# A change to a kernel

A Trainium2 kernel in raw Bass for eight cores. Each change is traced through the code before it is run; then its result is given, and at the end why.

## The inputs

From the reference program:

~~~python
kernel_name = 'mk_sandwich_d1_jaxref_4096_957ae6'
~~~

The reference program's inputs, by name, type and shape, before any split over the cores:

~~~text
L0_attn_u: float32 [4, 4096, 4096]
L0_attn_Lambda_ri: float32 [64, 2]
L0_attn_p_ri: float32 [64, 2]
L0_attn_q_ri: float32 [64, 2]
L0_attn_Vc_ri: float32 [64, 64, 2]
L0_attn_Ct_ri: float32 [1, 64, 2]
L0_attn_Bp: float32 [64, 1]
L0_attn_D: float32 [1]
L0_attn_log_step: float32 [1]
L0_ffn_gate_qweight: int32 [512, 11008]
L0_ffn_gate_scales: float32 [32, 11008]
L0_ffn_gate_qzeros: int32 [32, 1376]
L0_ffn_gate_g_idx: int32 [4096]
L0_ffn_up_qweight: int32 [512, 11008]
L0_ffn_up_scales: float32 [32, 11008]
L0_ffn_up_qzeros: int32 [32, 1376]
L0_ffn_up_g_idx: int32 [4096]
L0_ffn_down_qweight: int32 [1376, 4096]
L0_ffn_down_scales: float32 [86, 4096]
L0_ffn_down_qzeros: int32 [86, 512]
L0_ffn_down_g_idx: int32 [11008]
~~~

## The kernel

This version passes the check below. Parts that the changes do not touch are left out, as marked.

~~~python
import numpy as np
import ml_dtypes
import concourse.bass as bass
import concourse.mybir as mybir
from concourse.bass_utils import run_bass_kernel_spmd
F32 = mybir.dt.float32
BF16 = mybir.dt.bfloat16
U16 = mybir.dt.uint16
AF = mybir.ActivationFunctionType
ALU = mybir.AluOpType
P = 128
D = 4096
TOK = 2048
NT = TOK // P
INTER = 11008
NCH = INTER // P
EPS = 1e-5
NPL = 4
NG = 8
NBANK = 5
GB = [5, 6, 3, 4]
UB = [0, 1, 2, 7]
XSB = 7
NGRP = 22
RING = 4
NMG = 8
NKB = 11
TGW = 16384
UNITS = [(mg, kb) for mg in range(NMG) for kb in range(NKB)]
REM = [(0, 0), (2, 0), (0, 1), (2, 1), (1, 0), (1, 1)]
def inter_order():
    out = []
    for c in range(NCH):
        p = np.arange(P)
        if c < 80:
            kb, r = divmod(c, 8)
            s, h = divmod(r, 2)
            out.append(1024 * kb + 8 * p + 4 * h + s)
        else:
            third, nib = REM[c - 80]
            out.append(10240 + 2 * (128 * third + p) + nib)
    return np.concatenate(out)
def build_program():
    nc = bass.Bass("TRN2", target_bir_lowering=False)
    def dram_in(name, shape, dt):
        return nc.dram_tensor(name, list(shape), dt, kind="ExternalInput")
    x_h = dram_in("x", [TOK, D], F32)
    sp_h = dram_in("ssm", [P, 12], F32)
# ... lines 49 to 57 left out
    zq_h = {m: dram_in("zq" + m, [P, 736], U16) for m in "gu"}
    qd_h = dram_in("qwd", [NMG, NKB, P, 1024], U16)
    sd_h = dram_in("scd", [NCH, D], F32)
    zqd_h = dram_in("zqd", [P, 688], U16)
# ... lines 62 to 64 left out
    out_h = nc.dram_tensor("out", [TOK, D], F32, kind="ExternalOutput")
    x1_h = nc.dram_tensor("x1_scr", [TOK, D], F32, kind="Internal")
    kpad_h = nc.dram_tensor("kpad_scr", [4224], BF16, kind="Internal")
    zc_h = {m: nc.dram_tensor("zc_" + m, [NCH, D], U16, kind="Internal") for m in "gu"}
    zcd_h = nc.dram_tensor("zc_d", [NCH, D], U16, kind="Internal")
    hs_h = nc.dram_tensor("h_scr", [4, P, NCH, 512], BF16, kind="Internal")
    wd_h = nc.dram_tensor("wd_scr", [NMG, P, NCH, 512], BF16, kind="Internal")
    base = (nc.sbuf_base + 31) // 32 * 32
    top = nc.sbuf_top
    def sba(name, shape, dt, at):
        nbytes = int(np.prod(shape[1:])) * mybir.dt.size(dt)
        assert at % 32 == 0 and base + at + nbytes <= top, (name, at, nbytes)
        return nc.alloc_sbuf_tensor_at(name, list(shape), dt, offset=base + at)
    def run(start, end):
        cur = [start]
        def place(name, shape, dt):
            at = (cur[0] + 31) // 32 * 32
            cur[0] = at + int(np.prod(shape[1:])) * mybir.dt.size(dt)
            assert cur[0] <= end, (name, cur[0], end)
            return sba(name, shape, dt, at)
        return place
    XT = 3936
# ... lines 87 to 91 left out
    mv1, mv2, mv3, mv4 = (keep(f"mv{i}", [P, 2 * NT], F32) for i in (1, 2, 3, 4))
    nm1, nm2, nm3, nm4 = (keep(f"nm{i}", [P, NT], F32) for i in (1, 2, 3, 4))
# ... lines 94 to 98 left out
    st4 = [keep(f"st4_{i}", [P, 48], F32) for i in range(4)]
    xt = sba("xt", [P, 65536], BF16, XT)
    xps = xt[:].ap[0][0]
    def xt_ap(col, dims):
        return bass.AP(xt[:].tensor, xt[:].offset + col, [[xps, P]] + dims)
    def ubf(c):
        return xt[:, 3 * TGW + c * 512 + 256:3 * TGW + c * 512 + 384]
    def uT(c):
        return xt[:, 3 * TGW + c * 512 + 384:3 * TGW + c * 512 + 512]
    pa = run(XT, XT + 32768)
    tan = pa("tan_s", [P, 2048], F32)
    dd = pa("dd", [P, 2048], F32)
    den = pa("den", [P, 2048], F32)
    rr = pa("rr", [P, 2048], F32)
# ... lines 113 to 125 left out
    sig = pb("sig", [P, 1], F32)
    nsig = pb("nsig", [P, 1], F32)
    lam = pb("lam", [P, 2], F32)
    l2 = pb("l2", [P, 1], F32)
    sc1 = pb("sc1", [P, 1], F32)
# ... lines 131 to 165 left out
    hb = sba("hb", [P, NCH * 512], BF16, XT)
    orow = [sba(f"orow{i}", [P, D], F32, at) for i, at in
            enumerate([XT + 88064, XT + 104448, R0 + 8192, R0 + 24576])]
    xrow = [sba("xrow0", [P, D], F32, R0 + 40960), sba("xrow1", [P, D], F32, XT + 120832)]
    xlast = [sba(f"xlast{i}", [P, D], F32, XT + 16384 * i) for i in range(2)]
    ring = [sba(f"ring{i}", [P, 2048], BF16, R0 + 57344 + 4096 * i) for i in range(RING)]
    pbank = [nc.psum_tensor(f"pb{i}", [P, 512], F32).__enter__() for i in range(8)]
    def pbf(i):
        return pbank[i][:].bitcast(BF16)
    def colap(t, off, dims, rows=P):
        a = t[:]
        return bass.AP(a.tensor, a.offset + off, [[a.ap[0][0], rows]] + dims)
    def twice(t, n):
        return colap(t, 0, [[0, 2], [1, n]])
    sems = {}
    for nm in ["d_par", "d_tn0", "d_tn1", "d_tn2", "d_tn3", "d_tab", "d_id", "d_z", "d_zst", "d_kp", "d_t0", "d_t1", "d_t2", "d_t3",
               "d_x00", "d_x01", "d_x10", "d_x11", "d_x20", "d_x21",
               "d_x1s0", "d_x1s1",
               "d_g0", "d_g1", "d_u0", "d_u1", "d_wl", "d_h85", "d_wst", "d_hst",
               "d_hl0", "d_hl1", "d_hl2", "d_hl3",
               "d_r0", "d_r1", "d_r2", "d_r3", "d_xw0", "d_xw1", "d_xe0", "d_xe1",
               "p_a", "p_u", "p_conv", "p_xs", "p_g", "p_up", "p_d",
               "v_seq", "v_a", "v_dd", "v_vec", "v_rec", "v_z", "v_s1", "v_y", "v_s2", "v_x1", "v_s3",
               "v_wg", "v_wu", "v_wd", "v_h", "v_s4", "v_f",
               "a_seq", "a_a", "a_s1", "a_un", "a_uT", "a_r2", "a_nbx", "a_x1n", "a_xt",
               "a_silu", "a_ev", "a_f"]:
        sems[nm] = nc.alloc_semaphore(name=nm)
    for q in range(NGRP):
        sems[f"d_h{q}"] = nc.alloc_semaphore(name=f"d_h{q}")
    for tt in range(4):
        for q in range(4):
            sems[f"d_o{tt}_{q}"] = nc.alloc_semaphore(name=f"d_o{tt}_{q}")
    S = type("S", (), sems)
    d_x = [[S.d_x00, S.d_x01], [S.d_x10, S.d_x11], [S.d_x20, S.d_x21]]
    d_tn = [S.d_tn0, S.d_tn1, S.d_tn2, S.d_tn3]
    d_t = [S.d_t0, S.d_t1, S.d_t2, S.d_t3]
    d_x1s = [S.d_x1s0, S.d_x1s1]
    d_w = {"g": [S.d_g0, S.d_g1], "u": [S.d_u0, S.d_u1]}
    d_hl = [S.d_hl0, S.d_hl1, S.d_hl2, S.d_hl3]
    d_r = [S.d_r0, S.d_r1, S.d_r2, S.d_r3]
    d_xw = [S.d_xw0, S.d_xw1]
    d_xe = [S.d_xe0, S.d_xe1]
    d_o = [[sems[f"d_o{tt}_{q}"] for q in range(4)] for tt in range(4)]
    d_h = [sems[f"d_h{q}"] for q in range(NGRP)]
    v_w = {"g": S.v_wg, "u": S.v_wu}
    p_c = {"g": S.p_g, "u": S.p_up}
    seen = {}
    def W(eng, tag, sem, val):
        if val <= 0 or seen.get((tag, sem.name), 0) >= val:
            return
        seen[(tag, sem.name)] = val
        eng.wait_ge(sem, val)
    def n_g(t, g):
        return NG * t + NG - g
    def tg_outer(m, i):
        return (m == "g" and i == 0) or (m == "u" and i == NCH - 1)
    def n_plane(m, i, s):
        if s == NPL - 1:
            return 7 * i + 7
        return 7 * i + (4 + s if tg_outer(m, i) else 1 + s)
    def n_bank(m, i, tg):
        if tg_outer(m, i) and tg < 3:
            return 7 * i + tg + 1
        return 7 * i + 4 + tg
    def n_wgrp(M, q):
        return 25 * M + (25 if q == NGRP - 1 else q + 1)
    def n_obank(M, tt):
        return 25 * M + 22 + tt
    def extra(i):
        return 1 <= i <= 6
    def units_by(i):
        return min(len(UNITS), i + 1 + min(i, 6))
    blk = nc.Block().__enter__()
    @blk.sync
    def _(sy):
# ... lines 241 to 252 left out
        def load_x(t):
            for h in range(2):
                sy.dma_start(out=xb[t % 3][:, 2048 * h:2048 * h + 2048],
                             in_=bass.AP(x_h, t * P * D + 2048 * h, [[D, P], [1, 2048]])
                             ).then_inc(d_x[t % 3][h], 16)
# ... lines 258 to 271 left out
        def store_x1(t, h):
            sy.wait_ge(S.v_x1, 4 * t + 2 * h + 2)
            sy.dma_start(out=bass.AP(x1_h, t * P * D + 2048 * h, [[D, P], [1, 2048]]),
                         in_=xb[t % 3][:, 2048 * h:2048 * h + 2048]
                         ).then_inc(d_x1s[h], 16)
        def load_w(m, i):
            W(sy, "sy", v_w[m], NPL * (i - 1))
            ds = d_w[m][i % 2]
            sy.dma_start(out=qw[m][i % 2][:],
                         in_=bass.AP(qw_h[m], i * P * 1024, [[1024, P], [1, 1024]])
                         ).then_inc(ds, 16)
            sy.dma_start(out=sc[m][i % 2][:],
                         in_=bass.AP(sc_h[m], i * D, [[512, 8], [0, 16], [1, 512]])
                         ).then_inc(ds, 16)
            sy.dma_start(out=zz[m][i % 2][:],
                         in_=bass.AP(zc_h[m], i * D, [[512, 8], [0, 16], [1, 512]])
                         ).then_inc(ds, 16)
# ... lines 289 to 294 left out
        for m_ in range(NT):
            store_x1(m_, 0)
            store_x1(m_, 1)
            if m_ + 3 < NT:
                for h in range(2):
                    sy.wait_ge(d_x1s[h], 16 * (m_ + 1))
                sy.wait_ge(S.a_x1n, 4 * m_ + 4)
                load_x(m_ + 3)
            if m_ == NT - 3:
                sy.wait_ge(S.d_zst, 48)
                for h in range(2):
                    sy.wait_ge(d_x1s[h], 16 * (m_ + 1))
                sy.wait_ge(S.a_x1n, 4 * m_ + 4)
                load_w("g", 0)
            if m_ == NT - 2:
                for h in range(2):
                    sy.wait_ge(d_x1s[h], 16 * (m_ + 1))
                sy.wait_ge(S.a_x1n, 4 * m_ + 4)
                load_w("u", 0)
        for h in range(2):
            sy.wait_ge(d_x1s[h], 16 * NT)
        sy.wait_ge(S.a_x1n, 4 * NT)
        def load_unit(u):
            mg, kb = UNITS[u]
# ... lines 319 to 338 left out
        def store_unit(u):
            mg, kb = UNITS[u]
            n = 8 if kb < 10 else 6
            sy.wait_ge(S.v_wd, NPL * (u + 1))
            sy.dma_start(out=bass.AP(wd_h, mg * P * NCH * 512 + 8 * kb * 512,
                                     [[NCH * 512, P], [1, 512 * n]]),
                         in_=wdo[:, 0:512 * n]).then_inc(S.d_wst, 16)
        def store_h(i):
            sy.wait_ge(S.v_h, 4 * i + 4)
            sy.dma_start(out=bass.AP(hs_h, 512 * i, [[NCH * 512, P], [P * NCH * 512, 4], [1, 512]]),
                         in_=hT[:].rearrange("p (a b) -> p a b", a=4)).then_inc(S.d_hst, 16)
        def load_ring(n):
            M, q = divmod(n, NGRP)
            if n >= RING:
                W(sy, "sy", S.p_d, n_wgrp((n - RING) // NGRP, (n - RING) % NGRP))
            wide = min(4, NCH - 4 * q) * 512
            sy.dma_start(out=ring[n % RING][:, 0:wide],
                         in_=bass.AP(wd_h, (M % NMG) * P * NCH * 512 + q * 2048,
                                     [[NCH * 512, P], [1, wide]])
                         ).then_inc(d_r[n % RING], 16)
        def load_h(b, q):
            wide = min(4, NCH - 4 * q) * 512
            sy.dma_start(out=hb[:, q * 2048:q * 2048 + wide],
                         in_=bass.AP(hs_h, b * P * NCH * 512 + q * 2048,
                                     [[NCH * 512, P], [1, wide]])
                         ).then_inc(d_h[q], 16)
# ... lines 365 to 389 left out
        for tg in range(4):
            sy.wait_ge(S.v_h, 4 * (NCH - 1) + tg + 1)
            sy.dma_start(out=bass.AP(hs_h, tg * P * NCH * 512 + 512 * (NCH - 1),
                                     [[NCH * 512, P], [1, 512]]),
                         in_=hT[:, 512 * tg:512 * tg + 512]).then_inc(d_hl[tg], 16)
        nh = 0
        for n in range(RING, 4 * NMG * NGRP):
            load_ring(n)
            if n == NGRP - 2:
                for tg in range(4):
                    sy.wait_ge(d_hl[tg], 16)
                sy.dma_start(out=hb[:, 512 * (NCH - 1):512 * NCH],
                             in_=bass.AP(hs_h, 512 * (NCH - 1), [[NCH * 512, P], [1, 512]])
                             ).then_inc(S.d_h85, 16)
            b, k = divmod(n - RING + NGRP, NMG * NGRP)
            if 1 <= b <= 3 and k <= 2 * NGRP:
                while nh < min(NGRP * b, NGRP * (b - 1) + 4 * (k + 1) // 5):
                    load_h(b, nh % NGRP)
                    nh += 1
    @blk.gpsimd
    def _(g):
        for h in range(2):
            g.wait_ge(d_x1s[h], 16 * NT)
        g.wait_ge(S.p_up, 7 * NCH)
        g.wait_ge(S.v_h, 4 * NCH)
        g.wait_ge(S.d_wst, 16 * len(UNITS))
        def load_xrow(j, q):
            g.dma_start(out=xrow[j % 2][:, 1024 * q:1024 * q + 1024],
                        in_=bass.AP(x1_h, j * P * D + 1024 * q, [[D, P], [1, 1024]])
                        ).then_inc(d_xw[j % 2], 16)
        def store_out(j, q):
            g.wait_ge(S.v_f, 2 * j + q // 2 + 1)
            g.dma_start(out=bass.AP(out_h, j * P * D + 1024 * q, [[D, P], [1, 1024]]),
                        in_=orow[j % 4][:, 1024 * q:1024 * q + 1024]
                        ).then_inc(d_o[j % 4][q], 16)
        for tt in range(2):
            for q in range(4):
                g.wait_ge(S.p_d, n_wgrp(1, 8 * tt + 2 * q + 1))
                load_xrow(tt, q)
        for b in range(3):
            for tt in range(2):
                g.wait_ge(S.v_f, 2 * (4 * b + tt) + 2)
                for q in range(4):
                    g.wait_ge(S.p_d, n_wgrp(NMG * (b + 1), 8 * tt + 2 * q + 1))
                    load_xrow(4 * b + tt + 2, q)
                    if q == 3:
                        store_out(4 * b + tt, 0)
            for q in range(4):
                for tt in range(2 if q == 0 else 0, 4):
                    if q > 0:
                        g.wait_ge(S.p_d, n_wgrp(NMG * (b + 1) + q, 3 + 4 * tt))
                    store_out(4 * b + tt, q)
            for tt in range(2):
                for q in range(4):
                    g.wait_ge(S.p_d, n_wgrp(NMG * (b + 1) + 4, 8 * tt + 2 * q + 1))
                    load_xrow(4 * b + 4 + tt, q)
        for k in range(2):
            for q in range(4):
                g.wait_ge(S.p_d, n_wgrp(4 * NMG - 1, 3 + 4 * k + q))
                g.dma_start(out=xlast[k][:, 1024 * q:1024 * q + 1024],
                            in_=bass.AP(x1_h, (14 + k) * P * D + 1024 * q, [[D, P], [1, 1024]])
                            ).then_inc(d_xe[k], 16)
        for tt in range(4):
            for q in range(4):
                store_out(12 + tt, q)
        for tt in range(4):
            for q in range(4):
                g.wait_ge(d_o[tt][q], 64)
    @blk.scalar
    def _(sc_):
        seq = 0
        for p in range(4):
            sc_.dma_start(out=tan[64:128, 512 * p:512 * p + 512],
                          in_=bass.AP(tan_h, 2048 + 512 * p, [[0, 64], [1, 512]])
                          ).then_inc(d_tn[p], 16)
        sc_.wait_ge(S.d_par, 48)
        sc_.activation(out=step[:], in_=ssm[:, 10:11], func=AF.Exp).then_inc(S.a_a, 1)
        for p in range(4):
            sc_.wait_ge(S.v_dd, p + 1)
            sc_.activation(out=den[:, 512 * p:512 * p + 512], in_=dd[:, 512 * p:512 * p + 512],
                           func=AF.Square).then_inc(S.a_a, 1)
        def norm_u(t):
            nonlocal seq
            sc_.wait_ge(S.v_s1, t + 1)
            sc_.activation(out=r1[:, t:t + 1], in_=mv1[:, 2 * t + 1:2 * t + 2], func=AF.Ln,
                           bias=eps_t[:, 0:1]).then_inc(S.a_seq, 1)
            seq += 1
            sc_.wait_ge(S.a_seq, seq)
            sc_.activation(out=r1[:, t:t + 1], in_=r1[:, t:t + 1], func=AF.Exp,
                           scale=-0.5).then_inc(S.a_seq, 1)
            seq += 1
            sc_.wait_ge(S.a_seq, seq)
            sc_.mul(b1[:, t:t + 1], nm1[:, t:t + 1], r1[:, t:t + 1]).then_inc(S.a_seq, 1)
            seq += 1
            sc_.mul(s1[:, t:t + 1], ssm[:, 11:12], r1[:, t:t + 1]).then_inc(S.a_s1, 1)
            sc_.wait_ge(S.a_seq, seq)
            W(sc_, "a", S.p_u, NG * t)
            for h in (1, 0):
                sc_.activation(out=xt_ap(3 * TGW + 383 + 8192 * h, [[512, 16], [-1, 128]]),
                               in_=xb[t % 3][:, 2048 * h:2048 * h + 2048].rearrange(
                                   "p (a b) -> p a b", a=16),
                               func=AF.Identity, scale=r1[:, t:t + 1],
                               bias=b1[:, t:t + 1]).then_inc(S.a_un, 1)
        def copy_u(t, g):
            W(sc_, "a", S.p_u, n_g(t, g))
            if t > 0:
                W(sc_, "a", S.p_conv, n_g(t - 1, g))
            sc_.activation(out=xt_ap(3 * TGW + 4 * g * 512 + 384, [[512, 4], [1, 128]]),
                           in_=pbf(5 + g % 2)[:, 0:512].rearrange("p (a b) -> p a b", a=4),
                           func=AF.Identity).then_inc(S.a_uT, 1)
        def copy_x(t, s):
            sc_.wait_ge(S.p_xs, 4 * t + s + 1)
            W(sc_, "a", S.d_zst, 48)
            if t == NT - 2:
                W(sc_, "a", S.p_u, NG * NT)
            if t == NT - 1:
                W(sc_, "a", S.p_conv, NG * NT)
            sc_.activation(out=xt_ap((t // 4) * TGW + s * 512 + (t % 4) * 128,
                                     [[2048, 8], [1, 128]]),
                           in_=pbf(XSB).rearrange("p (a b) -> p a b", a=8),
                           func=AF.Identity).then_inc(S.a_xt, 1)
        def scale_y(t):
            nonlocal seq
            sc_.wait_ge(S.v_s2, t + 1)
            sc_.activation(out=r2[:, t:t + 1], in_=mv2[:, 2 * t + 1:2 * t + 2], func=AF.Ln,
                           bias=eps_t[:, 0:1]).then_inc(S.a_seq, 1)
            seq += 1
            sc_.wait_ge(S.a_seq, seq)
            sc_.activation(out=r2[:, t:t + 1], in_=r2[:, t:t + 1], func=AF.Exp,
                           scale=-0.5).then_inc(S.a_r2, 1)
            sc_.wait_ge(S.a_r2, t + 1)
            sc_.mul(nbx[:, t:t + 1], nm2[:, t:t + 1], r2[:, t:t + 1]).then_inc(S.a_nbx, 1)
        def norm_x1(t):
            nonlocal seq
            sc_.wait_ge(S.v_s3, t + 1)
            sc_.activation(out=r3[:, t:t + 1], in_=mv3[:, 2 * t + 1:2 * t + 2], func=AF.Ln,
                           bias=eps_t[:, 0:1]).then_inc(S.a_seq, 1)
            seq += 1
            sc_.wait_ge(S.a_seq, seq)
            sc_.activation(out=r3[:, t:t + 1], in_=r3[:, t:t + 1], func=AF.Exp,
                           scale=-0.5).then_inc(S.a_seq, 1)
            seq += 1
            sc_.wait_ge(S.a_seq, seq)
            sc_.mul(b3[:, t:t + 1], nm3[:, t:t + 1], r3[:, t:t + 1]).then_inc(S.a_seq, 1)
            seq += 1
            sc_.wait_ge(S.a_seq, seq)
        def part_x1(t, q):
            W(sc_, "a", S.p_xs, 4 * t + q - 1)
            sc_.activation(out=x1n[q % 2][:], in_=xb[t % 3][:, 1024 * q:1024 * q + 1024],
                           func=AF.Identity, scale=r3[:, t:t + 1],
                           bias=b3[:, t:t + 1]).then_inc(S.a_x1n, 1)
        norm_u(0)
        for g in range(NG - 1, -1, -1):
# ... lines 543 to 569 left out
            if t >= 1:
                copy_x(t - 1, 2)
            if more:
                copy_u(t + 1, 1)
            if t >= 1:
                copy_x(t - 1, 3)
            if more:
                copy_u(t + 1, 0)
        for i in range(NCH):
            for tg in range(4):
                sc_.wait_ge(S.p_g, n_bank("g", i, tg))
                W(sc_, "a", S.v_h, 4 * (i - 1) + tg + 1)
                sc_.activation(out=silu[tg][:], in_=pbank[GB[tg]][:],
                               func=AF.Silu).then_inc(S.a_silu, 1)
        for b in range(4):
            for mg in range(NMG):
                M = b * NMG + mg
                banks = GB if M % 2 == 0 else UB
                for tt in range(4):
                    sc_.wait_ge(S.p_d, n_obank(M, tt))
                    if M == 0:
                        W(sc_, "a", S.p_up, 7 * NCH)
                        for tg in range(4):
                            W(sc_, "a", d_hl[tg], 16)
                    if mg % 2 == 0:
                        W(sc_, "a", d_o[tt][mg // 2], 16 * b)
                    sc_.activation(out=orow[tt][:, 512 * mg:512 * mg + 512],
                                   in_=pbank[banks[tt]][:],
                                   func=AF.Identity).then_inc(S.a_ev, 1)
            for tt in range(4):
                j = 4 * b + tt
                sc_.wait_ge(S.v_s4, j + 1)
                sc_.activation(out=r4[:, j:j + 1], in_=mv4[:, 2 * j + 1:2 * j + 2], func=AF.Ln,
                               bias=eps_t[:, 0:1]).then_inc(S.a_seq, 1)
                seq += 1
                sc_.wait_ge(S.a_seq, seq)
                sc_.activation(out=r4[:, j:j + 1], in_=r4[:, j:j + 1], func=AF.Exp,
                               scale=-0.5).then_inc(S.a_seq, 1)
                seq += 1
                sc_.wait_ge(S.a_seq, seq)
                W(sc_, "a", S.a_nbx, j + 1)
                sc_.activation(out=c4[:, j:j + 1], in_=nm4[:, j:j + 1], func=AF.Identity,
                               scale=r4[:, j:j + 1], bias=nbx[:, j:j + 1]).then_inc(S.a_seq, 1)
                seq += 1
                sc_.wait_ge(S.a_seq, seq)
                for h in range(2):
                    half = orow[tt][:, 2048 * h:2048 * h + 2048]
                    sc_.activation(out=half, in_=half, func=AF.Identity,
                                   scale=r4[:, j:j + 1], bias=c4[:, j:j + 1]).then_inc(S.a_f, 1)
    @blk.vector
    def _(v):
        seq = 0
        def self_tick(inst):
            nonlocal seq
            inst.then_inc(S.v_seq, 1)
            seq += 1
        self_tick(v.memset(eps_t[:], EPS))
        self_tick(v.memset(vr2[:], 0.0))
        self_tick(v.memset(vd2[:], 0.0))
        v.wait_ge(S.a_a, 1)
        self_tick(v.tensor_scalar(out=sig[:], in0=step[:], scalar1=0.5, scalar2=None, op0=ALU.mult))
        self_tick(v.tensor_scalar(out=nsig[:], in0=step[:], scalar1=-0.5, scalar2=None, op0=ALU.mult))
        v.wait_ge(S.v_seq, seq)
        v.tensor_scalar(out=lam[:], in0=ssm[:, 0:2], scalar1=sig[:, 0:1], scalar2=None,
                        op0=ALU.mult).then_inc(S.v_a, 1)
        v.wait_ge(S.v_a, 1)
        for p in range(4):
            v.wait_ge(d_tn[p], 32)
            v.tensor_scalar(out=dd[:, 512 * p:512 * p + 512], in0=tan[:, 512 * p:512 * p + 512],
                            scalar1=lam[:, 1:2], scalar2=None,
                            op0=ALU.subtract).then_inc(S.v_dd, 1)
        self_tick(v.tensor_tensor(out=l2[:], in0=lam[:, 0:1], in1=lam[:, 0:1], op=ALU.mult))
        self_tick(v.tensor_tensor(out=sc1[:], in0=lam[:, 0:1], in1=nsig[:], op=ALU.mult))
        v.wait_ge(S.p_a, 1)
        self_tick(v.tensor_copy(out=ssm[:, 6:8], in_=pbank[1][:, 0:2]))
        l_re = colap(ssm, 2, [[2, 2], [0, 2]])
        l_im = colap(ssm, 3, [[2, 2], [0, 2]])
        q_re = colap(ssm, 6, [[0, 2], [2, 2]])
        q_im = colap(ssm, 7, [[0, 2], [2, 2]])
        v.wait_ge(S.v_seq, seq)
        def p22(i):
            return colap(pr4[i], 0, [[2, 2], [1, 2]])
        self_tick(v.tensor_tensor(out=p22(0), in0=l_re, in1=q_re, op=ALU.mult))
        self_tick(v.tensor_tensor(out=p22(1), in0=l_im, in1=q_im, op=ALU.mult))
        self_tick(v.tensor_tensor(out=p22(2), in0=l_re, in1=q_im, op=ALU.mult))
        self_tick(v.tensor_tensor(out=p22(3), in0=l_im, in1=q_re, op=ALU.mult))
        v.wait_ge(S.v_seq, seq)
        v_re = colap(vab, 0, [[2, 4]])
        v_im = colap(vab, 1, [[2, 4]])
        self_tick(v.tensor_tensor(out=v_re, in0=pr4[0][:], in1=pr4[1][:], op=ALU.add))
        self_tick(v.tensor_tensor(out=v_im, in0=pr4[2][:], in1=pr4[3][:], op=ALU.subtract))
        v.wait_ge(S.v_seq, seq)
        for h in range(2):
            lo, hi = 64 * h, 64 * h + 64
            self_tick(v.tensor_scalar(out=vr2[lo:hi, 8 * h:8 * h + 8], in0=vab[lo:hi, :],
                                      scalar1=sc1[lo:hi, 0:1], scalar2=None, op0=ALU.mult))
            self_tick(v.tensor_scalar(out=vd2[lo:hi, 8 * h:8 * h + 8:2], in0=vab[lo:hi, 1:8:2],
                                      scalar1=sig[lo:hi, 0:1], scalar2=None, op0=ALU.mult))
            v.tensor_scalar(out=vd2[lo:hi, 8 * h + 1:8 * h + 8:2], in0=vab[lo:hi, 0:8:2],
                            scalar1=nsig[lo:hi, 0:1], scalar2=None,
                            op0=ALU.mult).then_inc(S.v_vec, 1)
        def stats_x(t):
            for h in range(2):
                v.wait_ge(d_x[t % 3][h], 16 * (t // 3 + 1))
                for k in range(4 * h, 4 * h + 4):
                    self_tick(v.bn_stats(out=st1[t % 2][:, 6 * k:6 * k + 6],
                                         in_=xb[t % 3][:, 512 * k:512 * k + 512]))
            v.wait_ge(S.v_seq, seq)
            self_tick(v.bn_aggr(out=mv1[:, 2 * t:2 * t + 2], in_=st1[t % 2][:]))
            v.wait_ge(S.v_seq, seq)
            v.tensor_scalar(out=nm1[:, t:t + 1], in0=mv1[:, 2 * t:2 * t + 1], scalar1=-1.0,
                            scalar2=None, op0=ALU.mult).then_inc(S.v_s1, 1)
        for p in range(4):
            cut = slice(512 * p, 512 * p + 512)
            v.wait_ge(S.a_a, 2 + p)
            self_tick(v.tensor_scalar(out=den[:, cut], in0=den[:, cut], scalar1=l2[:, 0:1],
                                      scalar2=None, op0=ALU.add))
            v.wait_ge(S.v_seq, seq)
            self_tick(v.reciprocal(out=rr[:, cut], in_=den[:, cut]))
            v.wait_ge(S.v_seq, seq)
            v.tensor_tensor(out=dr[:, cut], in0=dd[:, cut], in1=rr[:, cut],
                            op=ALU.mult).then_inc(S.v_rec, 1)
        stats_x(0)
        v.wait_ge(S.p_a, 2)
        self_tick(v.tensor_copy(out=kk[:], in_=pbank[0][:, 0:256]))
        def kc(k):
            return colap(kk, k, [[8, 32]])
        tq = tab128[:, 0:32]
        v.wait_ge(S.d_tab, 32)
        v.wait_ge(S.v_seq, seq)
        self_tick(v.tensor_scalar(out=w1[:], in0=kc(6), scalar1=1.0, scalar2=None, op0=ALU.add))
        self_tick(v.tensor_tensor(out=ta[1][:], in0=kc(7), in1=kc(7), op=ALU.mult))
        self_tick(v.tensor_tensor(out=ta[2][:], in0=kc(2), in1=kc(4), op=ALU.mult))
        self_tick(v.tensor_tensor(out=ta[3][:], in0=kc(3), in1=kc(5), op=ALU.mult))
        self_tick(v.tensor_tensor(out=ta[4][:], in0=kc(2), in1=kc(5), op=ALU.mult))
        self_tick(v.tensor_tensor(out=ta[5][:], in0=kc(3), in1=kc(4), op=ALU.mult))
        v.wait_ge(S.v_seq, seq)
        self_tick(v.tensor_tensor(out=ta[0][:], in0=w1[:], in1=w1[:], op=ALU.mult))
        self_tick(v.tensor_tensor(out=ta[6][:], in0=ta[2][:], in1=ta[3][:], op=ALU.subtract))
        self_tick(v.tensor_tensor(out=ta[7][:], in0=ta[4][:], in1=ta[5][:], op=ALU.add))
        v.wait_ge(S.v_seq, seq)
        self_tick(v.tensor_tensor(out=nn[:], in0=ta[0][:], in1=ta[1][:], op=ALU.add))
        self_tick(v.tensor_tensor(out=ta[2][:], in0=ta[6][:], in1=w1[:], op=ALU.mult))
        self_tick(v.tensor_tensor(out=ta[3][:], in0=ta[7][:], in1=kc(7), op=ALU.mult))
        self_tick(v.tensor_tensor(out=ta[4][:], in0=ta[7][:], in1=w1[:], op=ALU.mult))
        self_tick(v.tensor_tensor(out=ta[5][:], in0=ta[6][:], in1=kc(7), op=ALU.mult))
        v.wait_ge(S.v_seq, seq)
        self_tick(v.reciprocal(out=rn[:], in_=nn[:]))
        self_tick(v.tensor_tensor(out=ta[0][:], in0=ta[2][:], in1=ta[3][:], op=ALU.add))
        self_tick(v.tensor_tensor(out=ta[1][:], in0=ta[4][:], in1=ta[5][:], op=ALU.subtract))
        v.wait_ge(S.v_seq, seq)
# ... lines 721 to 729 left out
        v.tensor_tensor(out=aa[0][:], in0=kr[:], in1=ta[4][:], op=ALU.subtract).then_inc(S.v_a, 1)
        v.tensor_tensor(out=aa[1][:], in0=ki[:], in1=ta[5][:], op=ALU.add).then_inc(S.v_a, 1)
        v.wait_ge(S.p_a, 3)
        self_tick(v.tensor_tensor(out=m12[:, 0:256], in0=pbank[2][0:32, 0:256],
                                  in1=tab32[:, 96:352], op=ALU.mult))
        v.tensor_tensor(out=m12[:, 256:512], in0=pbank[2][0:32, 0:256],
                        in1=tab32[:, 352:608], op=ALU.mult).then_inc(S.v_a, 1)
        v.wait_ge(S.p_a, 4)
        v.tensor_copy(out=ktb[:], in_=pbank[3][0:32, 0:P]).then_inc(S.v_a, 1)
        def unpack_z():
            v.wait_ge(S.d_z, 48)
            for m in "gu":
# ... lines 742 to 757 left out
                v.tensor_scalar(out=zu[m][:], in0=zu[m][:], scalar1=1, scalar2=None,
                                op0=ALU.add).then_inc(S.v_z, 1)
            for s in range(4):
                self_tick(v.tensor_scalar(
# ... lines 762 to 764 left out
            v.tensor_scalar(out=zud[:], in0=zud[:], scalar1=1, scalar2=None,
                            op0=ALU.add).then_inc(S.v_z, 1)
        def stats_y(t):
            v.wait_ge(S.v_seq, seq)
            self_tick(v.bn_aggr(out=mv2[:, 2 * t:2 * t + 2], in_=st2[t % 2][:]))
            v.wait_ge(S.v_seq, seq)
            v.tensor_scalar(out=nm2[:, t:t + 1], in0=mv2[:, 2 * t:2 * t + 1], scalar1=-1.0,
                            scalar2=None, op0=ALU.mult).then_inc(S.v_s2, 1)
        def make_x1(t):
            v.wait_ge(S.a_r2, t + 1)
            W(v, "v", S.a_un, 2 * t + 2)
            for q in range(4):
                cut = xb[t % 3][:, 1024 * q:1024 * q + 1024]
                v.scalar_tensor_tensor(out=cut, in0=yb[:, 1024 * q:1024 * q + 1024],
                                       scalar=r2[:, t:t + 1], in1=cut,
                                       op0=ALU.mult, op1=ALU.add).then_inc(S.v_x1, 1)
                v.wait_ge(S.v_x1, 4 * t + q + 1)
                for k in (2 * q, 2 * q + 1):
# ... lines 783 to 787 left out
            v.tensor_scalar(out=nm3[:, t:t + 1], in0=mv3[:, 2 * t:2 * t + 1], scalar1=-1.0,
                            scalar2=None, op0=ALU.mult).then_inc(S.v_s3, 1)
        def take_y(t):
            v.wait_ge(S.a_s1, t + 1)
            for g in range(NG - 1, -1, -1):
                n = n_g(t, g)
                cut = yb[:, 512 * g:512 * g + 512]
                v.wait_ge(S.p_conv, n)
                v.scalar_tensor_tensor(out=cut, in0=xb[t % 3][:, 512 * g:512 * g + 512],
                                       scalar=s1[:, t:t + 1],
                                       in1=pbank[(n - 1) % NBANK][:],
                                       op0=ALU.mult, op1=ALU.add).then_inc(S.v_y, 1)
                v.wait_ge(S.v_y, n)
                self_tick(v.bn_stats(out=st2[t % 2][:, 6 * g:6 * g + 6], in_=cut))
        def pair(t, at=0):
            return t[:, at:at + 1024].rearrange("p (a b) -> p a b", a=2)
        def unpack(out, src, s):
            self_tick(v.tensor_scalar(out=out, in0=src, scalar1=4 * s, scalar2=15,
                                      op0=ALU.logical_shift_right, op1=ALU.bitwise_and))
# ... lines 807 to 825 left out
        def deq_unit(u):
            mg, kb = UNITS[u]
            w, w16 = wdo, wdo.bitcast(U16)
            v.wait_ge(S.d_wl, sum(48 if UNITS[x][1] < 10 else 112 for x in range(u + 1)))
            W(v, "v", S.d_wst, 16 * u)
            if kb < 10:
                for s0 in (0, 2):
# ... lines 833 to 838 left out
                    for s in (s0, s0 + 1):
                        v.wait_ge(S.v_seq, seq - 1 + s - s0)
                        v.tensor_tensor(out=pair(w, 1024 * s), in0=pair(w, 1024 * s),
                                        in1=twice(sd, 512), op=ALU.mult).then_inc(S.v_wd, 1)
                return
            for s in (0, 1):
# ... lines 845 to 857 left out
            for s in (0, 1):
                v.tensor_tensor(out=w[:, 1024 * s:1024 * s + 1024],
                                in0=w[:, 1024 * s:1024 * s + 1024],
                                in1=sd[:, 0:1024], op=ALU.mult).then_inc(S.v_wd, 1)
            for s in (2, 3):
                v.tensor_tensor(out=w[:, 512 * s + 1024:512 * s + 1536],
                                in0=w[:, 512 * s + 1024:512 * s + 1536],
                                in1=sd[:, 1024:1536], op=ALU.mult).then_inc(S.v_wd, 1)
        def make_h(i):
            if i > 0:
                v.wait_ge(S.d_hst, 16 * i)
            for tg in range(4):
                v.wait_ge(S.a_silu, 4 * i + tg + 1)
                v.wait_ge(S.p_up, n_bank("u", i, tg))
                v.tensor_tensor(out=hT[:, 512 * tg:512 * tg + 512], in0=silu[tg][:],
                                in1=pbank[UB[tg]][:], op=ALU.mult).then_inc(S.v_h, 1)
        for t in range(NT + 1):
            if t >= 1:
# ... lines 876 to 883 left out
                deq("g", 0)
            if t < NT:
                take_y(t)
        deq("u", 0)
        done = 0
        for i in range(NCH):
            if i > 0:
                deq("g", i)
                make_h(i - 1)
                deq("u", i)
            for u in range(done, units_by(i)):
                deq_unit(u)
            done = units_by(i)
        make_h(NCH - 1)
        for b in range(4):
            for mg in range(NMG):
                M = b * NMG + mg
                for tt in range(4):
                    v.wait_ge(S.a_ev, 4 * M + tt + 1)
                    self_tick(v.bn_stats(out=st4[tt][:, 6 * mg:6 * mg + 6],
                                         in_=orow[tt][:, 512 * mg:512 * mg + 512]))
            for tt in range(4):
                j = 4 * b + tt
                v.wait_ge(S.v_seq, seq)
                self_tick(v.bn_aggr(out=mv4[:, 2 * j:2 * j + 2], in_=st4[tt][:]))
                v.wait_ge(S.v_seq, seq)
                v.tensor_scalar(out=nm4[:, j:j + 1], in0=mv4[:, 2 * j:2 * j + 1], scalar1=-1.0,
                                scalar2=None, op0=ALU.mult).then_inc(S.v_s4, 1)
            for tt in range(4):
                j = 4 * b + tt
                if j < 14:
                    row = xrow[j % 2]
                    v.wait_ge(d_xw[j % 2], 64 * (j // 2 + 1))
                else:
                    row = xlast[j - 14]
                    v.wait_ge(d_xe[j - 14], 64)
                for h in range(2):
                    half = orow[tt][:, 2048 * h:2048 * h + 2048]
                    v.wait_ge(S.a_f, 2 * j + h + 1)
                    v.tensor_tensor(out=half, in0=half,
                                    in1=row[:, 2048 * h:2048 * h + 2048],
                                    op=ALU.add).then_inc(S.v_f, 1)
    @blk.tensor
    def _(te):
        te.wait_ge(S.d_par, 48)
        te.matmul(pbank[1][:, 0:1], vct[:, 0:P], bp[:], start=True, stop=True)
        te.matmul(pbank[1][:, 1:2], vct[:, P:2 * P], bp[:], start=True,
                  stop=True).then_inc(S.p_a, 1)
        te.wait_ge(S.v_vec, 2)
        for p in range(4):
            te.wait_ge(S.v_rec, p + 1)
            for l0 in range(4 * p, 4 * p + 4):
                o = pbank[0][:, 16 * l0:16 * l0 + 16]
                te.matmul(o, rr[:, P * l0:P * l0 + P], vr2[:], start=True, stop=False)
                inst = te.matmul(o, dr[:, P * l0:P * l0 + P], vd2[:], start=False, stop=True)
        inst.then_inc(S.p_a, 1)
        te.wait_ge(S.d_tab, 32)
        te.wait_ge(S.v_a, 3)
        te.matmul(pbank[2][0:32, 0:256], aa[0][:], tab128[:, 32:288], start=True, stop=False)
        te.matmul(pbank[2][0:32, 0:256], aa[1][:], tab128[:, 288:544], start=False,
                  stop=True).then_inc(S.p_a, 1)
        te.wait_ge(S.v_a, 4)
        for k, gk in enumerate((0, 1, 2, 2)):
            inst = te.matmul(pbank[3][0:32, 0:P], tab32[:, 32 * gk:32 * gk + 32],
                             m12[:, P * k:P * k + P], start=(k == 0), stop=(k == 3))
        inst.then_inc(S.p_a, 1)
        te.wait_ge(S.d_id, 16)
        def turn_u(t, g):
            W(te, "p", S.a_un, 2 * t + (1 if g >= 4 else 2))
            W(te, "p", S.a_uT, n_g(t, g) - 2)
            for k in range(4):
                inst = te.transpose(pbf(5 + g % 2)[:, P * k:P * k + P], ubf(4 * g + k), ident[:])
            inst.then_inc(S.p_u, 1)
        def turn_x(t, s):
            W(te, "p", S.a_x1n, 4 * t + s + 1)
            W(te, "p", S.a_xt, 4 * t + s)
            for k in range(8):
                at = 4 * (k % 2) + k // 2
                inst = te.transpose(pbf(XSB)[:, P * k:P * k + P],
                                    x1n[s % 2][:, at:at + 1017:8], ident[:])
            inst.then_inc(S.p_xs, 1)
        def conv(t, g):
            n = n_g(t, g)
            bank = pbank[(n - 1) % NBANK]
            W(te, "p", S.v_y, n - NBANK)
            for c in range(4 * g - 1, -1, -1):
                W(te, "p", S.a_uT, n_g(t, c // 4))
                for k in range((4 * g - c + 3) // 8 + 1):
                    W(te, "p", d_t[k], 16)
                te.matmul(bank[:], uT(c), toep[:, P * (4 * g - c):P * (4 * g - c) + 512],
                          start=(c == 4 * g - 1), stop=False)
            for k in range(4):
                W(te, "p", S.a_uT, n_g(t, g))
                inst = te.matmul(bank[:, P * k:512], uT(4 * g + k), toep[:, 0:512 - P * k],
                                 start=(g == 0 and k == 0), stop=(k == 3))
# ... lines 979 to 1005 left out
        def mm(m, i, s, c, tg):
            bank = pbank[(GB if m == "g" else UB)[tg]]
            return te.matmul(bank[:], wt[m][:, P * c:P * c + P],
                             xt[:, TGW * tg + 512 * c:TGW * tg + 512 * c + 512],
                             start=(c == 0), stop=(c == 31))
        def product(m, i):
            free, gone = (S.a_silu, 4 * (i - 1)) if m == "g" else (S.v_h, 4 * (i - 1))
            for c in range(32):
                W(te, "p", v_w[m], NPL * i + c // 8 + 1)
                for tg in range(4):
                    if c == 0 and i > 0:
                        W(te, "p", free, gone + tg + 1)
                    inst = mm(m, i, c // 8, c, tg)
                    if c == 31 or (c % 8 == 7 and tg == 3):
                        inst.then_inc(p_c[m], 1)
        def product_by_bank(m, i, tg):
            if i > 0:
                W(te, "p", S.a_silu if m == "g" else S.v_h, 4 * (i - 1) + tg + 1)
            for c in range(32):
                W(te, "p", v_w[m], NPL * i + c // 8 + 1)
                inst = mm(m, i, c // 8, c, tg)
                if c == 31 or (c % 8 == 7 and tg == 3):
                    inst.then_inc(p_c[m], 1)
        te.wait_ge(S.v_y, NG * NT)
        for tg in range(3):
            te.wait_ge(S.a_xt, 16 * tg + 16)
            product_by_bank("g", 0, tg)
        for s in range(4):
            turn_x(NT - 1, s)
        te.wait_ge(S.a_xt, 64)
        product_by_bank("g", 0, 3)
        product("u", 0)
# ... lines 1038 to 1044 left out
        for b in range(4):
            for mg in range(NMG):
                M = b * NMG + mg
                banks = GB if M % 2 == 0 else UB
                for q in range(NGRP):
# ... lines 1050 to 1055 left out
                    for c in cs:
                        here = hT if M == 0 and c == NCH - 1 else hb
                        at = 0 if M == 0 and c == NCH - 1 else 512 * c
                        if here is hT:
                            te.wait_ge(S.v_h, 4 * (NCH - 1) + 1)
                        for tt in range(4):
                            if c == 0:
# ... lines 1063 to 1073 left out
                            if c == NCH - 1 or (c == cs[-1] and tt == 3):
                                inst.then_inc(S.p_d, 1)
                    n += 1
    blk.__exit__(None, None, None)
# ... lines 1078 to 1084 left out
        half = np.pi * ell / 4096
        half = np.where(ell == 2048, np.float64(np.float32(np.pi)) / 2, half)
# ... lines 1087 to 1101 left out
_NC_CACHE = {}
def layout_gate(qweight, scales, qzeros, order):
    q = np.ascontiguousarray(qweight[:, order]).view(np.uint16)
    q = q.reshape(4, P, NCH, P, 2).transpose(2, 1, 4, 0, 3)
    s = scales[:, order].reshape(4, 8, NCH, P).transpose(2, 1, 0, 3)
    main = np.ascontiguousarray(qzeros[:, 0:1280]).view(np.uint16)
    main = main.reshape(4, 8, 10, 4, 32, 2).transpose(1, 0, 3, 2, 5, 4).reshape(P, 20, 32)
    tail = np.ascontiguousarray(qzeros[:, 1280:1376]).view(np.uint8)
    tail = tail.reshape(4, 8, 3, 4, 32).transpose(1, 0, 3, 2, 4).reshape(P, 3, 32)
    tail = tail[:, [0, 2, 1], :].astype(np.uint16)
    z = np.concatenate([main, tail], axis=1)
    return (np.ascontiguousarray(q).reshape(NCH, P, 1024),
            np.ascontiguousarray(s).reshape(NCH, D), np.ascontiguousarray(z).reshape(P, 736))
def layout_down(qweight, qzeros):
    main = np.ascontiguousarray(qweight[0:1280]).view(np.uint16)
    main = main.reshape(10, P, NMG, 512, 2).transpose(2, 0, 1, 4, 3)
    tail = np.ascontiguousarray(qweight[1280:1376]).view(np.uint8).reshape(96, D, 4)
    tail = np.ascontiguousarray(tail.transpose(0, 2, 1)).reshape(3, P, NMG, 512)
    low = np.ascontiguousarray(np.stack([tail[0], tail[1]], axis=-1)).view(np.uint16)[..., 0]
    high = tail[2].astype(np.uint16)
    tail = np.stack([low, high], axis=2).transpose(1, 0, 2, 3)[:, None]
    q = np.concatenate([main, tail], axis=1)
    z = np.ascontiguousarray(qzeros).view(np.uint16)
    return np.ascontiguousarray(q).reshape(NMG, NKB, P, 1024), z.reshape(P, 688)
# ... lines 1126 to 1132 left out
    def arr(name, dt, shape):
        return np.ascontiguousarray(np.asarray(inputs[name]).reshape(shape), dt)
    lam = arr("L0_attn_Lambda_ri", np.float32, (64, 2))
# ... lines 1136 to 1167 left out
~~~

## The check

Each version is built for the chip and then run in the instruction-level simulator with its race detector on. The run must end, and the outputs must be finite and agree with the reference within bounds. A version can fail by a data race, a semaphore race, a deadlock, NaN or inf, wrong values, a read of memory that it has not written, or a refusal by the build. The simulator fills memory that was never written with NaN and refuses most reads of bytes that still belong to an earlier tile. The race detector takes semaphore waits and drains, with what follows from them, as order. Queue order serves between TensorE's matmuls and transposes, except in the row-tile case below; on another engine it does not order a compute instruction's write after an earlier compute instruction's read, whatever the distance. It also counts as data races, when nothing orders them, two engines on one PSUM bank and 32-partition quadrant, reads included; two matmuls from different row tiles of one tiling mode into one bank and quadrant; and two Pool instructions in which different Q7 cores both read or both write the same 16 partitions, the cores being counted from each operand's start partition. A wait on an engine's compute instruction covers its earlier compute instructions. Most reads of SBUF or PSUM bytes last written under another tensor's name are refused, padding included.

## Change 1, to the kernel above

~~~diff
--- before.py
+++ after.py
@@ -27,6 +27,7 @@
 NKB = 11
 TGW = 16384
 UNITS = [(mg, kb) for mg in range(NMG) for kb in range(NKB)]
+LAST = [2, 3, 0, 1]
 REM = [(0, 0), (2, 0), (0, 1), (2, 1), (1, 0), (1, 1)]
 def inter_order():
     out = []
@@ -186,8 +187,8 @@
                "d_r0", "d_r1", "d_r2", "d_r3", "d_xw0", "d_xw1", "d_xe0", "d_xe1",
                "p_a", "p_u", "p_conv", "p_xs", "p_g", "p_up", "p_d",
                "v_seq", "v_a", "v_dd", "v_vec", "v_rec", "v_z", "v_s1", "v_y", "v_s2", "v_x1", "v_s3",
-               "v_wg", "v_wu", "v_wd", "v_h", "v_s4", "v_f",
-               "a_seq", "a_a", "a_s1", "a_un", "a_uT", "a_r2", "a_nbx", "a_x1n", "a_xt",
+               "v_wg", "v_wu", "v_wd", "v_h", "v_s4", "v_st", "v_f",
+               "a_seq", "a_a", "a_s1", "a_un", "a_r0", "v_l2", "a_uT", "a_r2", "a_nbx", "a_x1n", "a_xt",
                "a_silu", "a_ev", "a_f"]:
         sems[nm] = nc.alloc_semaphore(name=nm)
     for q in range(NGRP):
@@ -418,7 +419,7 @@
                         in_=bass.AP(x1_h, j * P * D + 1024 * q, [[D, P], [1, 1024]])
                         ).then_inc(d_xw[j % 2], 16)
         def store_out(j, q):
-            g.wait_ge(S.v_f, 2 * j + q // 2 + 1)
+            g.wait_ge(S.v_f, 4 * j + q + 1)
             g.dma_start(out=bass.AP(out_h, j * P * D + 1024 * q, [[D, P], [1, 1024]]),
                         in_=orow[j % 4][:, 1024 * q:1024 * q + 1024]
                         ).then_inc(d_o[j % 4][q], 16)
@@ -428,7 +429,7 @@
                 load_xrow(tt, q)
         for b in range(3):
             for tt in range(2):
-                g.wait_ge(S.v_f, 2 * (4 * b + tt) + 2)
+                g.wait_ge(S.v_f, 4 * (4 * b + tt) + 4)
                 for q in range(4):
                     g.wait_ge(S.p_d, n_wgrp(NMG * (b + 1), 8 * tt + 2 * q + 1))
                     load_xrow(4 * b + tt + 2, q)
@@ -466,8 +467,17 @@
         sc_.activation(out=step[:], in_=ssm[:, 10:11], func=AF.Exp).then_inc(S.a_a, 1)
         for p in range(4):
             sc_.wait_ge(S.v_dd, p + 1)
-            sc_.activation(out=den[:, 512 * p:512 * p + 512], in_=dd[:, 512 * p:512 * p + 512],
-                           func=AF.Square).then_inc(S.a_a, 1)
+            cut = slice(512 * p, 512 * p + 512)
+            sc_.activation(out=den[:, cut], in_=dd[:, cut], func=AF.Square).then_inc(S.a_a, 1)
+            if p == 0:
+                sc_.wait_ge(S.v_l2, 1)
+            sc_.wait_ge(S.a_a, 2 + p)
+            sc_.activation(out=rr[:, cut], in_=den[:, cut], func=AF.Ln,
+                           bias=l2[:, 0:1]).then_inc(S.a_seq, 1)
+            seq += 1
+            sc_.wait_ge(S.a_seq, seq)
+            sc_.activation(out=rr[:, cut], in_=rr[:, cut], func=AF.Exp,
+                           scale=-1.0).then_inc(S.a_r0, 1)
         def norm_u(t):
             nonlocal seq
             sc_.wait_ge(S.v_s1, t + 1)
@@ -585,8 +595,10 @@
             for mg in range(NMG):
                 M = b * NMG + mg
                 banks = GB if M % 2 == 0 else UB
-                for tt in range(4):
+                for tt in (LAST if M == 4 * NMG - 1 else range(4)):
                     sc_.wait_ge(S.p_d, n_obank(M, tt))
+                    if M == 4 * NMG - 1 and tt < 2:
+                        sc_.wait_ge(S.v_st, tt + 1)
                     if M == 0:
                         W(sc_, "a", S.p_up, 7 * NCH)
                         for tg in range(4):
@@ -612,9 +624,11 @@
                                scale=r4[:, j:j + 1], bias=nbx[:, j:j + 1]).then_inc(S.a_seq, 1)
                 seq += 1
                 sc_.wait_ge(S.a_seq, seq)
-                for h in range(2):
-                    half = orow[tt][:, 2048 * h:2048 * h + 2048]
-                    sc_.activation(out=half, in_=half, func=AF.Identity,
+                if b == 3:
+                    W(sc_, "a", S.a_ev, 16 * NMG)
+                for q in range(4):
+                    part = orow[tt][:, 1024 * q:1024 * q + 1024]
+                    sc_.activation(out=part, in_=part, func=AF.Identity,
                                    scale=r4[:, j:j + 1], bias=c4[:, j:j + 1]).then_inc(S.a_f, 1)
     @blk.vector
     def _(v):
@@ -633,13 +647,14 @@
         v.tensor_scalar(out=lam[:], in0=ssm[:, 0:2], scalar1=sig[:, 0:1], scalar2=None,
                         op0=ALU.mult).then_inc(S.v_a, 1)
         v.wait_ge(S.v_a, 1)
+        v.tensor_tensor(out=l2[:], in0=lam[:, 0:1], in1=lam[:, 0:1],
+                        op=ALU.mult).then_inc(S.v_l2, 1)
         for p in range(4):
             v.wait_ge(d_tn[p], 32)
             v.tensor_scalar(out=dd[:, 512 * p:512 * p + 512], in0=tan[:, 512 * p:512 * p + 512],
                             scalar1=lam[:, 1:2], scalar2=None,
                             op0=ALU.subtract).then_inc(S.v_dd, 1)
-        self_tick(v.tensor_tensor(out=l2[:], in0=lam[:, 0:1], in1=lam[:, 0:1], op=ALU.mult))
-        self_tick(v.tensor_tensor(out=sc1[:], in0=lam[:, 0:1], in1=nsig[:], op=ALU.mult))
+        self_tick(v.tensor_tensor(out=sc1[:], in0=lam[:, 0:1], in1=sig[:], op=ALU.mult))
         v.wait_ge(S.p_a, 1)
         self_tick(v.tensor_copy(out=ssm[:, 6:8], in_=pbank[1][:, 0:2]))
         l_re = colap(ssm, 2, [[2, 2], [0, 2]])
@@ -664,9 +679,9 @@
             self_tick(v.tensor_scalar(out=vr2[lo:hi, 8 * h:8 * h + 8], in0=vab[lo:hi, :],
                                       scalar1=sc1[lo:hi, 0:1], scalar2=None, op0=ALU.mult))
             self_tick(v.tensor_scalar(out=vd2[lo:hi, 8 * h:8 * h + 8:2], in0=vab[lo:hi, 1:8:2],
-                                      scalar1=sig[lo:hi, 0:1], scalar2=None, op0=ALU.mult))
+                                      scalar1=nsig[lo:hi, 0:1], scalar2=None, op0=ALU.mult))
             v.tensor_scalar(out=vd2[lo:hi, 8 * h + 1:8 * h + 8:2], in0=vab[lo:hi, 0:8:2],
-                            scalar1=nsig[lo:hi, 0:1], scalar2=None,
+                            scalar1=sig[lo:hi, 0:1], scalar2=None,
                             op0=ALU.mult).then_inc(S.v_vec, 1)
         def stats_x(t):
             for h in range(2):
@@ -681,11 +696,14 @@
                             scalar2=None, op0=ALU.mult).then_inc(S.v_s1, 1)
         for p in range(4):
             cut = slice(512 * p, 512 * p + 512)
-            v.wait_ge(S.a_a, 2 + p)
-            self_tick(v.tensor_scalar(out=den[:, cut], in0=den[:, cut], scalar1=l2[:, 0:1],
-                                      scalar2=None, op0=ALU.add))
+            v.wait_ge(S.a_r0, p + 1)
+            v.wait_ge(S.v_l2, 1)
+            self_tick(v.scalar_tensor_tensor(out=den[:, cut], in0=den[:, cut],
+                                             scalar=l2[:, 0:1], in1=rr[:, cut],
+                                             op0=ALU.add, op1=ALU.mult))
             v.wait_ge(S.v_seq, seq)
-            self_tick(v.reciprocal(out=rr[:, cut], in_=den[:, cut]))
+            self_tick(v.scalar_tensor_tensor(out=rr[:, cut], in0=den[:, cut], scalar=-2.0,
+                                             in1=rr[:, cut], op0=ALU.add, op1=ALU.mult))
             v.wait_ge(S.v_seq, seq)
             v.tensor_tensor(out=dr[:, cut], in0=dd[:, cut], in1=rr[:, cut],
                             op=ALU.mult).then_inc(S.v_rec, 1)
@@ -899,16 +917,23 @@
             for mg in range(NMG):
                 M = b * NMG + mg
                 for tt in range(4):
-                    v.wait_ge(S.a_ev, 4 * M + tt + 1)
-                    self_tick(v.bn_stats(out=st4[tt][:, 6 * mg:6 * mg + 6],
-                                         in_=orow[tt][:, 512 * mg:512 * mg + 512]))
-            for tt in range(4):
-                j = 4 * b + tt
-                v.wait_ge(S.v_seq, seq)
-                self_tick(v.bn_aggr(out=mv4[:, 2 * j:2 * j + 2], in_=st4[tt][:]))
-                v.wait_ge(S.v_seq, seq)
-                v.tensor_scalar(out=nm4[:, j:j + 1], in0=mv4[:, 2 * j:2 * j + 1], scalar1=-1.0,
-                                scalar2=None, op0=ALU.mult).then_inc(S.v_s4, 1)
+                    j = 4 * b + tt
+                    stat = st4[tt][:, 6 * mg:6 * mg + 6]
+                    if M == 4 * NMG - 1 and tt < 2:
+                        v.wait_ge(S.p_d, n_obank(M, tt))
+                        v.bn_stats(out=stat, in_=pbank[UB[tt]][:]).then_inc(S.v_st, 1)
+                        v.wait_ge(S.v_st, tt + 1)
+                    else:
+                        v.wait_ge(S.a_ev, 4 * M + LAST.index(tt) + 1 if M == 4 * NMG - 1
+                                  else 4 * M + tt + 1)
+                        self_tick(v.bn_stats(out=stat, in_=orow[tt][:, 512 * mg:512 * mg + 512]))
+                    if mg == NMG - 1:
+                        v.wait_ge(S.v_seq, seq)
+                        self_tick(v.bn_aggr(out=mv4[:, 2 * j:2 * j + 2], in_=st4[tt][:]))
+                        v.wait_ge(S.v_seq, seq)
+                        v.tensor_scalar(out=nm4[:, j:j + 1], in0=mv4[:, 2 * j:2 * j + 1],
+                                        scalar1=-1.0, scalar2=None,
+                                        op0=ALU.mult).then_inc(S.v_s4, 1)
             for tt in range(4):
                 j = 4 * b + tt
                 if j < 14:
@@ -917,11 +942,10 @@
                 else:
                     row = xlast[j - 14]
                     v.wait_ge(d_xe[j - 14], 64)
-                for h in range(2):
-                    half = orow[tt][:, 2048 * h:2048 * h + 2048]
-                    v.wait_ge(S.a_f, 2 * j + h + 1)
-                    v.tensor_tensor(out=half, in0=half,
-                                    in1=row[:, 2048 * h:2048 * h + 2048],
+                for q in range(4):
+                    part = orow[tt][:, 1024 * q:1024 * q + 1024]
+                    v.wait_ge(S.a_f, 4 * j + q + 1)
+                    v.tensor_tensor(out=part, in0=part, in1=row[:, 1024 * q:1024 * q + 1024],
                                     op=ALU.add).then_inc(S.v_f, 1)
     @blk.tensor
     def _(te):
~~~

### Trace

1. Hunks in order.
- `LAST = [2, 3, 0, 1]`: evacuation order for the final M.
- Semaphores `v_st`, `a_r0` and `v_l2` are added.
- `store_out` and the `xrow` reload wait on `v_f` counted four per row tile.
- ScalarE adds Ln and Exp from `den` into `rr`.
- ScalarE's evacuation of M = 31 runs in `LAST` order with waits on `v_st`.
- The final scaling works in quarters, with an `a_ev` wait at b = 3.
- `l2` moves up; `sc1` uses `sig`.
- The two `vd2` factors are swapped.
- VectorE's reciprocal becomes two `scalar_tensor_tensor` steps.
- Statistics are merged per tt; for M = 31, tt < 2 they read PSUM.
- The residual add works in quarters.

2. Algebra of the reciprocal. Let d = dd² + l2. ScalarE leaves `den` = dd² and `rr` = exp(-ln d) = r0. VectorE then makes `den` = (dd² + l2)·r0, and `rr` = (d·r0 − 2)·r0, which is −(2 − d·r0)·r0: a Newton step with the sign reversed. `dr` = dd·rr is therefore negative as well. Are both signs undone? `vr2` = vab·sc1, and sc1 went from lam_re·nsig to lam_re·sig, so it flips. The even columns of `vd2` go from sig to nsig and the odd ones from nsig to sig, so both flip. The matmuls use only the products rr·vr2 and dr·vd2, so each product keeps its sign. The printed readers of `rr` and `dr` are these matmuls and no others.

3. Precision. At ell = 2048 the tangent is on the order of 2e7, so d is about 5e14 and ln d about 34. An fp32 rounding there costs a few 1e-6 relative in r0, and Newton squares it. Even the 165 ulp which the Trainium skill's ScalarE page measures for exp is about 2e-5, which squares to below fp32 resolution. d is at least lam_re², so Ln sees a positive argument unless lam_re is zero, in which case the old reciprocal was in the same trouble at dd = 0. The immediate -2.0 and the [P,1] pointer `l2` are both legal scalars; all operands are fp32 in SBUF and span the same partitions.

4. Ordering of the new front part. `l2` is written after `v.wait_ge(S.v_a, 1)`, so `lam` has landed. ScalarE reads it after `sc_.wait_ge(S.v_l2, 1)`, VectorE after `v.wait_ge(S.v_l2, 1)`. For p = 0, Square gives a_a = 2 and the wait is 2 + 0; for p = 3 it gives 5 and the wait is 5. Ln writes `rr`, `a_seq` reaches seq, Exp reads and rewrites it and raises `a_r0` to p + 1. VectorE's wait on `a_r0` covers Exp, and also the earlier Ln's read of `den`, so the in-place write of `den` is ordered. Its own chain `den` → `rr` → `dr` has a `v_seq` wait between each pair. TensorE's `v_rec` wait covers those earlier writes. `sc1` reads `sig`, and the `v_seq` wait before `lam` covers it; `nsig` likewise.

5. Can this start-up cycle? VectorE issues `l2` and then all four `dd` pieces, waiting only on `d_tn`, whose DMAs ScalarE queues before anything else. ScalarE then needs `v_dd` and `v_l2`, both already issued upstream. VectorE later asks for `a_r0`, which needs nothing further from VectorE. No cycle. In the Python, `seq` is the enclosing function's own variable in this loop, so `seq += 1` binds properly, and the later `nonlocal` users continue from 4.

6. `rr`, `den` and `dd` lie where `xt` is written later. Is the last ScalarE access ordered before `copy_x`? Square and Ln are self-waited; the last Exp is awaited by VectorE through `a_r0`, whose result goes by `v_rec` to TensorE, and `copy_x` waits on `p_xs`, later on TensorE. Ordered. Ln is the first writer of each `rr` piece and nothing reads it earlier.

7. Final statistics, b < 3. For M = 7, tt = 0, VectorE waits for a_ev ≥ 29, runs `bn_stats`, waits on `v_seq`, then aggregates `st4[0]`; all eight of its groups are under that wait. `v_s4` becomes 1. ScalarE's in-place scaling of `orow[0]` after `v_s4` thus follows both its own eight copies (through a_ev = 29) and every `bn_stats` read. tt = 3 waits for 32. In the next block, writes to `st4[tt]` follow an aggregation already awaited. That holds at b = 1 and b = 2 by the same formulas.

8. M = 31 by hand. It is odd, so `banks` is UB = [0, 1, 2, 7]. The PE counts for tt are 797, 798, 799, 800. ScalarE goes first to tt = 2 (bank 2, a_ev 125) and tt = 3 (bank 7, a_ev 126). VectorE meanwhile reads bank 0 at 797 and bank 1 at 798, raising `v_st` to 1 and 2. ScalarE touches bank 0 only after v_st ≥ 1 and bank 1 only after v_st ≥ 2. So no bank has two engines: while VectorE reads bank 1, ScalarE may be on 2, 7 or 0. The last matmul into bank 0 is the c = 85 one that brings 797, given the increment line `if c == NCH - 1`; the lines choosing `cs` are left out, but the old ScalarE wait rests on the same count. The Trainium skill's PSUM page allows VectorE reads there at fp32, and forbids collisions by bank and quadrant; the one-PSUM-input limit is kept.

9. VectorE's values of `a_ev`: tt = 2 waits 124 + LAST.index(2) + 1 = 125, tt = 3 waits 126, matching ScalarE's order. For tt = 0, `bn_aggr` needs the PSUM `bn_stats`, closed by `v.wait_ge(S.v_st, tt + 1)`, and groups 0 to 6, closed by `v_seq`.

10. Does scaling of `orow[0]` at j = 12 follow ScalarE's own late copy (a_ev = 127)? `v_s4` no longer implies it, because the statistics came from PSUM. `W(sc_, "a", S.a_ev, 16 * NMG)` waits for 128, and 32·4 = 128 copies exist. One wait at tt = 0 covers the remaining tiles too. Deadlock here? ScalarE's first two copies need only `p_d`; VectorE's first two statistics need only `p_d` and itself. No cycle. TensorE has no later M that needs these banks released in a different order.

11. Quarters. `a_f` gets 4 per j; VectorE waits 4j + q + 1: j = 0 gives 1 to 4, j = 15 gives 61 to 64. `v_f` likewise, and `store_out(15, 3)` waits for 64, the exact total. The `xrow` reload for row tile j + 2 waits 4j + 4, when all four reads of `xrow[j % 2]` are done: b = 0, tt = 1 waits 8, and b = 2, tt = 1 waits 40. Output columns 1024q match on the three engines. The reuse of `orow` by evacuation still waits on `d_o[tt][mg // 2]`, whose store follows that quarter's add. No old two-per-tile wait on `v_f` or `a_f` remains in the printed lines; the SP lines left out cannot be checked for one.

12. Weighing: signs cancel, counts agree, and no cycle was found. The riskiest new access is VectorE's read of banks 0 and 1 beside ScalarE's evacuation, closed by `sc_.wait_ge(S.v_st, tt + 1)`, with the in-place scaling behind the `a_seq` waits and the `a_ev` wait of 128. The forecast is a pass, with residual doubt on unseen lines.

Verdict before the run: it passes the check (chance of passing: 92 in 100).

### Result

The version passed the check. It also gave the right result on a Trainium2 chip.

## Why change 1 passed

A near version failed with a data race:

~~~text
PsumBankConflict: PSUM bank conflict (core 0): DVE READ(pb0) and the earlier Activation READ(pb0) both use PSUM bank 0, partitions 0-31, and nothing orders them: the earlier instruction is Activation instruction #1018 and engine DVE is only synchronized with Activation instructions through #1017.
Prior Instruction I-6000 : ACT Activation out=[dt.float32@orow0_151_set+3584:[[4096, 128], [1, 512]]] in=[dt.float32@pb0_set:[[512, 128], [1, 512]], 0, 1, 0] func=ActivationFunctionType.Identity  update:S[a_ev]++1
Current Instruction I-15058 : DVE BNStats out=[dt.float32@st4_0_69_set+42:[[48, 128], [1, 6]]] in=[dt.float32@pb0_set:[[512, 128], [1, 512]]]  update:S[v_seq]++1
~~~

From that version to this one:

~~~diff
--- before.py
+++ after.py
@@ -28,4 +28,5 @@
 TGW = 16384
 UNITS = [(mg, kb) for mg in range(NMG) for kb in range(NKB)]
+LAST = [2, 3, 0, 1]
 REM = [(0, 0), (2, 0), (0, 1), (2, 1), (1, 0), (1, 1)]
 def inter_order():
@@ -187,5 +188,5 @@
                "p_a", "p_u", "p_conv", "p_xs", "p_g", "p_up", "p_d",
                "v_seq", "v_a", "v_dd", "v_vec", "v_rec", "v_z", "v_s1", "v_y", "v_s2", "v_x1", "v_s3",
-               "v_wg", "v_wu", "v_wd", "v_h", "v_s4", "v_f",
+               "v_wg", "v_wu", "v_wd", "v_h", "v_s4", "v_st", "v_f",
                "a_seq", "a_a", "a_s1", "a_un", "a_r0", "v_l2", "a_uT", "a_r2", "a_nbx", "a_x1n", "a_xt",
                "a_silu", "a_ev", "a_f"]:
@@ -595,6 +596,8 @@
                 M = b * NMG + mg
                 banks = GB if M % 2 == 0 else UB
-                for tt in range(4):
+                for tt in (LAST if M == 4 * NMG - 1 else range(4)):
                     sc_.wait_ge(S.p_d, n_obank(M, tt))
+                    if M == 4 * NMG - 1 and tt < 2:
+                        sc_.wait_ge(S.v_st, tt + 1)
                     if M == 0:
                         W(sc_, "a", S.p_up, 7 * NCH)
@@ -622,4 +625,6 @@
                 seq += 1
                 sc_.wait_ge(S.a_seq, seq)
+                if b == 3:
+                    W(sc_, "a", S.a_ev, 16 * NMG)
                 for q in range(4):
                     part = orow[tt][:, 1024 * q:1024 * q + 1024]
@@ -913,18 +918,21 @@
                 M = b * NMG + mg
                 for tt in range(4):
-                    if M < 4 * NMG - 1:
-                        v.wait_ge(S.a_ev, 4 * M + tt + 1)
-                        part = orow[tt][:, 512 * mg:512 * mg + 512]
+                    j = 4 * b + tt
+                    stat = st4[tt][:, 6 * mg:6 * mg + 6]
+                    if M == 4 * NMG - 1 and tt < 2:
+                        v.wait_ge(S.p_d, n_obank(M, tt))
+                        v.bn_stats(out=stat, in_=pbank[UB[tt]][:]).then_inc(S.v_st, 1)
+                        v.wait_ge(S.v_st, tt + 1)
                     else:
-                        v.wait_ge(S.p_d, n_obank(M, tt))
-                        part = pbank[UB[tt]][:]
-                    self_tick(v.bn_stats(out=st4[tt][:, 6 * mg:6 * mg + 6], in_=part))
-            for tt in range(4):
-                j = 4 * b + tt
-                v.wait_ge(S.v_seq, seq)
-                self_tick(v.bn_aggr(out=mv4[:, 2 * j:2 * j + 2], in_=st4[tt][:]))
-                v.wait_ge(S.v_seq, seq)
-                v.tensor_scalar(out=nm4[:, j:j + 1], in0=mv4[:, 2 * j:2 * j + 1], scalar1=-1.0,
-                                scalar2=None, op0=ALU.mult).then_inc(S.v_s4, 1)
+                        v.wait_ge(S.a_ev, 4 * M + LAST.index(tt) + 1 if M == 4 * NMG - 1
+                                  else 4 * M + tt + 1)
+                        self_tick(v.bn_stats(out=stat, in_=orow[tt][:, 512 * mg:512 * mg + 512]))
+                    if mg == NMG - 1:
+                        v.wait_ge(S.v_seq, seq)
+                        self_tick(v.bn_aggr(out=mv4[:, 2 * j:2 * j + 2], in_=st4[tt][:]))
+                        v.wait_ge(S.v_seq, seq)
+                        v.tensor_scalar(out=nm4[:, j:j + 1], in0=mv4[:, 2 * j:2 * j + 1],
+                                        scalar1=-1.0, scalar2=None,
+                                        op0=ALU.mult).then_inc(S.v_s4, 1)
             for tt in range(4):
                 j = 4 * b + tt
~~~

The weakest place is the last evacuation, M = 31, where VectorE now takes statistics straight from banks 0 and 1 while ScalarE copies the same banks out. For bank 0 both engines wait for the same count, `n_obank(31, 0)` = 797, so `p_d` orders neither against the other.

The near version had only that. The message names the pair: ScalarE's Activation into `orow0`+3584 (512·7) and VectorE's BNStats into `st4_0`+42 (6·7), both reading pb0, with VectorE synchronized only through #1017, one short of #1018.

Here `for tt in (LAST if M == 4 * NMG - 1 else range(4)):` sends ScalarE to banks 2 and 7 first. `sc_.wait_ge(S.v_st, tt + 1)` then holds it off bank 0 until `v_st` is 1 and off bank 1 until it is 2, each raised by the `bn_stats` itself. For tt 2 and 3 VectorE reads `orow` after `a_ev` 125 and 126, so it reads neither bank 2 nor bank 7. The PSUM statistics no longer prove ScalarE's copies of tt 0 and 1 done, but the `a_seq` waits on ScalarE's later activations still order the in-place scaling; `W(sc_, "a", S.a_ev, 16 * NMG)` (128) only repeats that order.

The rule, that two engines may not use one bank and quadrant unordered, reads included, stands in the message and on the PSUM skill page.

The trace in hindsight. Step 8 decided it; the hazard that step 10 asks about was already closed by the `a_seq` waits.

Step 5 is false: `d_tn`, "whose DMAs ScalarE queues before anything else". `v.wait_ge(d_tn[p], 32)` needs 32, and ScalarE's printed DMA adds 16 per piece; the other 16 must come from lines not printed. No cycle follows from that, as the pass shows.

Step 2 is false in "these matmuls and no others": VectorE also reads `rr`, in `in1=rr[:, cut]` of the Newton step and of the `dr` product, as the step itself uses. The sign argument stands.

Step 3's tangent size rests on a table left out, and step 8's count partly on the unprinted choice of `cs`. The result settles the precision and sign doubts within the check's bounds, and the unseen SP waits.

To carry over. When a reader on another engine is moved from an SBUF copy to the PSUM bank being copied, check that a semaphore orders the two readers, and that whatever relied on the old copy wait is still covered by some wait, its own or one on a later compute instruction of the copying engine.
